# A change to a kernel

A Trainium2 kernel in Tile. Each change is traced through the code before it is run; then its result is given, and at the end why.

## The inputs

From the reference program:

~~~python
kernel_name = 'mk_gnn_resnorm_d4_gnn_r32_a3ec62'
~~~

The reference program's inputs, by name, type and shape:

~~~text
x: float32 [3125, 128]
src: int32 [100000]
dst: int32 [100000]
edge_attr_3: float32 [100000, 3]
edge_type_500: int32 [100000]
edge_type_8: int32 [100000]
node_type_4: int32 [3125]
L0_gnn_z: float32 [500, 64]
L0_gnn_Wc_w: float32 [192, 128]
L0_gnn_P_w: float32 [320, 128]
L0_gnn_y_w: float32 [128, 8]
L0_gnn_residual_weight: float32 [1]
L1_gnn_W1: float32 [128, 128]
L1_gnn_b1: float32 [128]
L1_gnn_W2: float32 [128, 128]
L1_gnn_b2: float32 [128]
L2_gnn_Wq: float32 [128, 128]
L2_gnn_Wk: float32 [128, 128]
L2_gnn_Wv: float32 [128, 128]
L2_gnn_We: float32 [3, 4]
L2_gnn_Wo: float32 [128, 128]
L2_gnn_bo: float32 [128]
L2_gnn_Wm: float32 [256, 128]
L2_gnn_bm: float32 [128]
L3_gnn_W_Q: float32 [4, 128, 128]
L3_gnn_W_K: float32 [4, 128, 128]
L3_gnn_W_V: float32 [4, 128, 128]
L3_gnn_W_edge: float32 [8, 128, 128]
L3_gnn_mu: float32 [8]
~~~

## The kernel

This version passes the check below. Parts that the changes do not touch are left out, as marked.

~~~python
from contextlib import ExitStack
import concourse.bass as bass
import concourse.tile as tile
from concourse import mybir
from concourse.masks import make_identity
from concourse._compat import with_exitstack
F32 = mybir.dt.float32
F16 = mybir.dt.float16
BF16 = mybir.dt.bfloat16
I32 = mybir.dt.int32
AF = mybir.ActivationFunctionType
OP = mybir.AluOpType
AX = mybir.AxisListType
PSUM = bass.MemoryType.PSUM
DRAM = bass.MemoryType.DRAM
P = 128
N = 3125
NT = 25
NP = NT * P
E = 100000
# ... lines 21 to 24 left out
W = 8
D = 128
# ... lines 27 to 29 left out
NET = 8
H = 8
R = 64
HC = 2 * D + H
# ... lines 34 to 36 left out
CAP = [57, 42, 40, 39, 38, 37, 36, 35, 35, 34, 33, 33, 32, 31, 31, 30, 30, 29, 28, 28, 27, 26, 25, 24, 21]
assert len(CAP) == NT
OFF = [sum(CAP[:t]) for t in range(NT + 1)]
NS = OFF[NT]
PW = 6
ETAIL = 128
# ... lines 43 to 51 left out
def chunks(t):
    return [(s, min(W, CAP[t] - s)) for s in range(0, CAP[t], W)]
def segments(t):
    cs = chunks(t)
    n = -(-len(cs) // 3)
    runs = [cs[i * len(cs) // n:(i + 1) * len(cs) // n] for i in range(n)]
    return [(run[0][0], sum(run[-1]), run) for run in runs]
def runs(t):
    n = (3 * CAP[t] + 2 * W) // (4 * W)
    k, part = CAP[t] // W, CAP[t] % W
    rest = [part] * (part > 0) + [W] * (k - n)
    k = n + len(rest)
    cs, s = [], 0
    for i in range(k):
        mult = (i + 1) * n // k > i * n // k
        w = W if mult else rest.pop(0)
        cs.append((s, w, mult))
        s += w
    m = -(-k // 3)
    return [cs[i * k // m:(i + 1) * k // m] for i in range(m)]
@with_exitstack
def tile_gnn(ctx, tc, a, out):
    nc = tc.nc
    V, A, G, T = nc.vector, nc.scalar, nc.gpsimd, nc.tensor
    const = ctx.enter_context(tc.tile_pool(name="const", bufs=1))
    dram = ctx.enter_context(tc.tile_pool(name="dram", bufs=1, space=DRAM))
    late = ctx.enter_context(tc.tile_pool(name="late", bufs=1))
    early = ExitStack()
    slots = early.enter_context(tc.tile_pool(name="slots", bufs=1))
# ... lines 81 to 104 left out
    before = const.tile([P, SUP * P], BF16, name="before")
# ... lines 106 to 209 left out
    def edge_table(key, unsorted, payload, between):
        table = dram.tile([E + ETAIL, PW], I32, name="edge_table")
        keep = const.tile([P, NT, 4], F32, name="order_sb_d")
        with tc.tile_pool(name="key_d", bufs=1) as kp, tc.tile_pool(name="kw_d", bufs=3) as kw, \
                tc.tile_pool(name="kps_d", bufs=1, space=PSUM) as ps:
# ... lines 215 to 231 left out
            run = kp.tile([P, NT + 1, P], BF16, name="run")
# ... lines 233 to 241 left out
            total = kp.tile([P, P], F32, name="total")
# ... lines 243 to 251 left out
                at = kw.tile([P, 4, P], F32, name="at")
# ... lines 253 to 278 left out
            for t in range(NT):
                put = kw.tile([P, NT, 4], F32, name="put")
# ... lines 281 to 284 left out
            with tc.If(unsorted > 0):
# ... lines 286 to 288 left out
                def put(c, pos):
                    unordered("edge_table", scatter(table, pos, payload[:, c, :], bounds_check=E - 1,
                                                    oob_is_err=False), "places differ")
# ... lines 292 to 310 left out
    V.tensor_scalar(yw8, yw, 0.8, None, op0=OP.mult)
    zq = slots.tile([P, NK, 4 * R], BF16, name="zq")
    G.memset(zq[:, :, 3 * R:], 0.0)
    def tables(tp, ps):
        yw2 = tp.tile([P, H], F32, name="yw2", bufs=1)
        V.tensor_scalar(yw2, yw, 0.2, None, op0=OP.mult)
# ... lines 317 to 325 left out
        def table(src, n, width, w, dst, parts=None):
            for r in range(0, dst.shape[0], P):
                k = min(P, n - r)
                xt = tp.tile([P, width], F32, name=f"xt{width}")
                if k < P:
                    G.memset(xt, 0.0)
                nc.sync.dma_start(xt[:k], src[r:r + k])
                xps = ps.tile([P, P], F32, name="xps", tag="ohT_ps")
                T.transpose(xps[:width], xt, ident)
                xT = tp.tile([P, P], F32, name="xT")
                A.activation(xT[:width], xps[:width], AF.Copy)
                hps = ps.tile([P, HC], F32, name="hps", tag="look", bufs=2)
                T.matmul(hps, xT[:width], w, start=True, stop=True)
                h = tp.tile([P, HC + R], F32, name="h")
                A.activation(h[:, :HC], hps, AF.Copy)
                if parts is not None:
                    V.tensor_copy(h[:, HC:], xt)
                    rest = tp.tile([P, R], F32, name="rest")
                    for i in range(3):
                        p = parts[:, r // P, i * R:(i + 1) * R]
                        V.tensor_copy(p, xt if i == 0 else rest)
                        if i < 2:
                            V.tensor_sub(rest, xt if i == 0 else rest, p)
                nc.sync.dma_start(dst[r:r + P], h[:, :dst.shape[1]])
        table(a["L0_gnn_z"], NREL, R, zw[:R], z_tab, zq)
        table(a["x"], N, D, w0[:, D:D + HC], h_tab)
    with tc.tile_pool(name="edges", bufs=1) as ep:
# ... lines 353 to 388 left out
        with tc.tile_pool(name="fallp", bufs=1, space=PSUM) as ps:
# ... lines 390 to 411 left out
    od = Order("d", order_d)
# ... lines 413 to 418 left out
    with tc.tile_pool(name="overp", bufs=1, space=PSUM) as ps:
# ... lines 420 to 423 left out
        V.tensor_scalar(rounds, rounds0, 3, None, op0=OP.arith_shift_right)
# ... lines 425 to 431 left out
    with tc.tile_pool(name="srcp", bufs=1) as sp, tc.tile_pool(name="srcq", bufs=2, space=PSUM) as ps:
# ... lines 433 to 442 left out
            live = sp.tile([P, max(CAP)], F32, name="live", bufs=2)
# ... lines 444 to 449 left out
        V.tensor_scalar(rel, rel, float(PADREL), None, op0=OP.add)
        V.tensor_scalar(srcs, srcs, float(NP), None, op0=OP.add)
        digit = sp.tile([P, NS], I32, name="digit")
        V.tensor_scalar(digit, srcs, 127, None, op0=OP.bitwise_and)
        V.tensor_scalar(srclo, digit, 1.0, None, op0=OP.add)
        V.tensor_scalar(digit, srcs, 7, None, op0=OP.arith_shift_right)
# ... lines 456 to 479 left out
    def count_up(pool, ps):
        up = ps.tile([P, P, 2], BF16, name="c_up")
        of = up.rearrange("p d s -> p (d s)")
        ri = pool.tile([P, 1], I32, name="c_ri")
        V.tensor_copy(ri, rowid)
        V.tensor_scalar(ri, ri, 1, None, op0=OP.arith_shift_right)
# ... lines 486 to 492 left out
    def one_hots(to, nums, n, up, of=P):
# ... lines 494 to 498 left out
    def counts(t, cp, ps, up):
# ... lines 500 to 508 left out
        V.tensor_tensor_scan(inc, oh, oh, 0.0, op0=OP.add, op1=OP.max)
# ... lines 510 to 535 left out
        for s0 in range(0, n, SG):
# ... lines 537 to 549 left out
            for s in range(k):
                T.matmul(perm, ohb[:, s // 2, :, s % 2], oha[:, s // 2, :, :, s % 2], start=(s0 + s == 0),
                         stop=(s0 + s == n - 1))
        ends = cp.tile([P, 2, NAX + NAX % 2], BF16, name="c_ends")
        V.tensor_scalar(ends[:, 0, :NA], perm[:, :NA], -1.0, None, op0=OP.add)
        A.activation(ends[:, 1, :NA], perm[:, NA:], AF.Copy)
        cs = cp.tile([P, NP], BF16, name="c_sb")
        for c in range(NCW):
# ... lines 558 to 572 left out
            A.activation(cs[:, c * CW:c * CW + w], cps[:, :w], AF.Copy)
# ... lines 574 to 582 left out
    def behind(pool, body):
        cur = pool.tile([P, NT], F32, name="cur", bufs=1)
        V.tensor_add(cur, od.start, caps)
        left = pool.tile([P, NT], F32, name="left", bufs=1)
        V.tensor_sub(left, od.deg, caps)
        trips = nc.values_load(rounds, min_val=0, max_val=E)
        with tc.For_i(0, trips, 1):
            live = pool.tile([P, NT], F32, name="live")
            V.tensor_scalar(live, left, 0.0, None, op0=OP.is_gt)
# ... lines 592 to 595 left out
            for t in range(NT):
# ... lines 597 to 599 left out
                V.tensor_scalar(mk, slotid[:, :W], left[:, t:t + 1], NEG, op0=OP.is_ge, op1=OP.mult)
                on = pool.tile([P, W], F32, name="on")
                V.tensor_scalar(on, slotid[:, :W], left[:, t:t + 1], None, op0=OP.is_lt)
                rl = pool.tile([P, W], I32, name="rl")
                V.scalar_tensor_tensor(rl, pl[:, :, 1], float(-PADREL), on, op0=OP.add, op1=OP.mult)
                V.tensor_scalar(rl, rl, float(PADREL), None, op0=OP.add)
                body(t, pl, mk, rl)
            V.tensor_scalar(cur, cur, float(W), None, op0=OP.add)
            V.tensor_scalar(left, left, float(-W), None, op0=OP.add)
    def softmax(pool, lg, n, heads, m, l, ex=None):
        corr, rest = weights(pool, lg, n, heads, m, l, ex)
        rest()
        return corr
    def weights(pool, lg, n, heads, m, l, ex=None):
        ex = lg if ex is None else ex
        mx = pool.tile([P, heads], F32, name="mx")
        V.tensor_reduce(mx, lg.rearrange("p s h -> p h s"), AX.X, OP.max)
        mn = pool.tile([P, heads], F32, name="mn")
        V.tensor_max(mn, m, mx)
        corr = pool.tile([P, heads], F32, name="corr")
        V.tensor_sub(corr, m, mn)
        V.tensor_sub(lg, lg, mn.unsqueeze(1).to_broadcast([P, n, heads]))
        A.activation(ex, lg, AF.Exp)
        A.activation(corr, corr, AF.Exp)
        def rest():
            V.tensor_copy(m, mn)
            sm = pool.tile([P, heads], F32, name="sm")
            V.tensor_reduce(sm, ex.rearrange("p s h -> p h s"), AX.X, OP.add)
            V.tensor_mul(l, l, corr)
            V.tensor_add(l, l, sm)
        return corr, rest
    def faded(acc, corr, heads):
        acch = acc.rearrange("p (h d) -> p h d", h=heads)
        V.tensor_mul(acch, acch, corr.unsqueeze(2).to_broadcast([P, heads, D // heads]))
    def transposed(pool, ps, x, name, tag="tp"):
# ... lines 635 to 637 left out
        A.activation(xT, tp, AF.Copy)
        return xT
    def layernorm(pool, dst, y, t):
# ... lines 641 to 646 left out
        A.activation(sd, sd, AF.Sqrt)
# ... lines 648 to 656 left out
    def put(table, o, t, rows):
        unordered(f"rows_{table.name}", scatter(table, o.ids(t), rows), "nodes differ")
    x1_tab = dram.tile([NP, D], F32, name="x1_tab")
    xq_tab = dram.tile([NP, 2 * D], F32, name="xq_tab")
    kv_tab = dram.tile([NP, 2 * D], F32, name="kv_tab")
    ktv_tab = dram.tile([NP, NET * 2 * D], F32, name="ktv_tab")
    u_tab = dram.tile([P, NT * 3 * D], BF16, name="u_tab")
    sums_tab = dram.tile([NP, D + R], F32, name="sums_tab")
    with tc.tile_pool(name="l0", bufs=2) as wp, tc.tile_pool(name="l0s", bufs=1) as sp, \
            tc.tile_pool(name="l0p", bufs=2, space=PSUM) as ps, tc.tile_pool(name="l0q", bufs=1, space=PSUM) as ps1, \
# ... lines 667 to 673 left out
        gates = sp.tile([1, 2 * sum(len(run) for t in range(NT) for run in runs(t))], F32, name="gates")
# ... lines 675 to 677 left out
        nc.sync.dma_start(sums_tab.rearrange("(t p) d -> p t d", p=P),
                          nosum.unsqueeze(1).to_broadcast([P, NT, D + R]))
# ... lines 680 to 683 left out
        def own(t):
            x = wp.tile([P, D], F32, name="x", bufs=3)
            G.memset(x, 0.0)
            gather(x, a["x"], od.ids(t), bounds_check=N - 1, oob_is_err=False)
            return x
        def prologue(t, x):
# ... lines 690 to 693 left out
            A.activation(hw, pw, AF.Copy)
            hq = wp.tile([P, 3, D], BF16, name="hq")
            A.activation(hq[:, 0, :], pw[:, :D], AF.Copy)
            hrest = wp.tile([P, D], F32, name="hrest")
            V.tensor_sub(hrest, pw[:, :D], hq[:, 0, :])
            A.activation(hq[:, 1, :], hrest, AF.Copy)
            V.tensor_sub(hq[:, 2, :], hrest, hq[:, 1, :])
            return hw, hq
        def argument(hq, k):
            pre = ps.tile([P, 4, P], F32, name="pre")
            for i in range(3):
                T.matmul(pre[:, :k], hq[:, i, :], identb.unsqueeze(1).to_broadcast([P, k, P]), start=(i == 0),
                         stop=False)
            return pre
        def logits(pre, k, lg_ps, g=None):
            low = wp.tile([P, 4, P], F32, name="low")
            A.activation(low[:, :k], pre[:, :k], AF.Relu)
            if g is not None:
                A.activation(gates[:1, g:g + 1], low[:1, 0, :1], AF.Copy)
            for s in range(k):
                T.matmul(lg_ps[:, s, :], low[:, s, :], yw8, start=True, stop=True)
        def halved(v, n, last=None):
            while n > 2:
# ... lines 717 to 719 left out
            if n == 2:
                V.tensor_add(v[:, 0] if last is None else last, v[:, 0], v[:, 1])
        def held(rows, g):
            if g is not None and g >= LEAD:
                G.tensor_copy(rows[:1, :, 0], gates[:1, g - LEAD:g - LEAD + 1].to_broadcast([1, rows.shape[1]]))
        def gathered(hq, idx, rl, n, za, lg_ps, g=None):
            hs = wp.tile([P, W, HC], F32, name="hs", bufs=8)
            zs = wp.tile([P, W, HC + R], F32, name="zs")
            for s in range(n):
                if s % 4 == 0:
                    held(hs[:, s:min(s + 4, n)], None if g is None else g + s // 4)
                gather(hs[:, s, :], h_tab, idx(s))
                gather(zs[:, s, :], z_tab, rl[:, s:s + 1])
            V.tensor_add(hs[:, :n], hs[:, :n], zs[:, :n, :HC])
            halved(zs[:, :, HC:], n)
            V.tensor_add(za, za, zs[:, 0, HC:])
            for s0 in range(0, n, 4):
                k = min(4, n - s0)
                pre = argument(hq, k)
                for s in range(k):
                    T.matmul(pre[:, s, :], hs[:, s0 + s, :D], ident, start=False, stop=(s == k - 1))
                logits(pre, k, lg_ps[:, s0:s0 + k], None if g is None else g + s0 // 4)
# ... lines 742 to 749 stand in the diff
                              .to_broadcast([P, n * P]))
            ohs = []
            for i in range(NK):
                oh = wp.tile([P, W * P], BF16, name="oh", bufs=NK + 2)
                V.tensor_scalar(oh[:, :n * P], rb[:, :n * P], relid[:, i:i + 1], None, op0=OP.is_equal)
                ohs.append(oh)
            zT = wp.tile([P, W * P], F32, name="zT")
            for s0 in range(0, n, 4):
                k = min(4, n - s0)
                cols = slice(s0 * P, (s0 + k) * P)
# ... lines 760 to 764 left out
                A.activation(zT[:, cols], zps, AF.Copy)
                pre = argument(hq, k)
                T.matmul(pre[:, :k], zw[:, :D], zT[:, cols], start=False, stop=False)
                for s in range(k):
                    T.matmul(pre[:, s, :], hs[:, s0 + s, :D], ident, start=False, stop=(s == k - 1))
                logits(pre, k, lg_ps[:, s0:s0 + k], g + s0 // 4)
            for s0 in range(0, n, 3):
                k = min(3, n - s0)
                t_ps = ps1.tile([P, 3, HC - D], F32, name="t_ps")
                for s in range(k):
                    T.matmul(t_ps[:, s, :], zT[:, (s0 + s) * P:(s0 + s + 1) * P], zw[:, D:], start=True, stop=True)
                V.tensor_add(hs[:, s0:s0 + k, D:], hs[:, s0:s0 + k, D:], t_ps[:, :k])
            assert n == W
# ... lines 778 to 780 left out
            halved(zh, W // 2, zbT if first else None)
            if not first:
                V.tensor_add(zbT, zbT, zh[:, 0])
            return hs
        def masked(lg_ps, hss, n, mk):
            lg = wp.tile([P, max(CAP), H], F32, name="lgs")
            for s0, w, hs in hss:
                V.tensor_add(lg[:, s0:s0 + w], lg_ps[:, s0:s0 + w], hs[:, :w, 2 * D:])
            V.tensor_add(lg[:, :n], lg[:, :n], mk.unsqueeze(2).to_broadcast([P, n, H]))
            return lg
        def spread(ac, hs, ex, n):
            val = hs[:, :n, D:2 * D]
            valh = val.rearrange("p s (h d) -> p s h d", h=H)
            V.tensor_tensor(valh, valh, ex.unsqueeze(3).to_broadcast([P, n, H, D // H]), op=OP.mult)
            halved(hs[:, :, D:2 * D], n)
            V.tensor_add(ac, ac, hs[:, 0, D:2 * D])
        def behind0(t, pl, mk, rl):
            _, hq = prologue(t, own(t))
            ac, za, az = sums_of(t)
            lg_ps = ps1.tile([P, max(CAP), H], F32, name="lg")
            hs = gathered(hq, lambda s: pl[:, s, 0:1], rl, W, za, lg_ps)
            lg = masked(lg_ps, [(0, W, hs)], W, mk)
            corr = softmax(wp, lg[:, :W], W, H, m[:, t, :], l[:, t, :])
            faded(ac, corr, H)
            spread(ac, hs, lg[:, :W], W)
# ... lines 806 to 808 left out
        def all_counts():
            for t in range(NT):
                yield from counts(t, cp, ps1, up)
        steps = all_counts()
        n_steps = sum(4 + -(-CAP[t] // SG) + NCW for t in range(NT))
        done = 0.0
        def close(t, x, hw, ac, za, zbT):
# ... lines 816 to 818 left out
            A.activation(zaT, zaT_ps[:R], AF.Copy)
# ... lines 820 to 823 left out
            V.tensor_scalar(zb, zb_ps, od.rdeg[:, t:t + 1], None, op0=OP.mult)
# ... lines 825 to 837 left out
            A.activation(mf[:, 1:, :], mf[:, 1:, :], AF.Exp)
            V.tensor_mul(l[:, t, :], l[:, t, :], mf[:, 2, :])
            V.tensor_add(l[:, t, :], l[:, t, :], mf[:, 1, :])
            rl = wp.tile([P, H], F32, name="rcl")
            V.reciprocal(rl, l[:, t, :])
            V.tensor_mul(mf[:, 1:, :], mf[:, 1:, :], rl.unsqueeze(1).to_broadcast([P, 2, H]))
            def heads(ap):
                return ap.rearrange("p (h d) -> p h d", h=H)
            ts = self_[:, D:]
            V.tensor_mul(heads(ac), heads(ac), mf[:, 2, :].unsqueeze(2).to_broadcast([P, H, D // H]))
            V.tensor_mul(heads(ts), heads(ts), mf[:, 1, :].unsqueeze(2).to_broadcast([P, H, D // H]))
            V.tensor_add(ac, ac, ts)
            V.scalar_tensor_tensor(ac, x, rw, ac, op0=OP.mult, op1=OP.add)
            V.scalar_tensor_tensor(ac, ac, 0.2, ac, op0=OP.mult, op1=OP.max)
            has = wp.tile([P, 2], F32, name="has")
            V.tensor_scalar(has[:, 0:1], od.deg[:, t:t + 1], 0.0, None, op0=OP.is_gt)
            V.tensor_scalar(has[:, 1:2], od.deg[:, t:t + 1], 0.0, 1.0, op0=OP.is_le, op1=OP.add)
# ... lines 855 to 863 stand in the diff
            u3 = wp.tile([P, 3, D], BF16, name="u3")
            A.activation(u3[:, 0, :], u_ps, AF.Copy)
            rest = wp.tile([P, D], F32, name="rest")
            V.tensor_sub(rest, u_ps, u3[:, 0, :])
            V.tensor_copy(u3[:, 1, :], rest)
            V.tensor_sub(u3[:, 2, :], rest, u3[:, 1, :])
# ... lines 870 to 876 stand in the diff
                owed.pop(0)()
# ... lines 878 to 894 stand in the diff
                        unset = False
                    else:
# ... lines 897 to 902 stand in the diff
                    while done > 0:
                        next(steps, None)
                        done -= 1
                s0, s1 = run[0][0], sum(run[-1][:2])
                with tc.high_priority(offset=AHEAD):
                    lg = masked(lg_ps[:, s0:s1], hss, s1 - s0, mask[:, OFF[t] + s0:OFF[t] + s1])
                    corr, rest = weights(wp, lg[:, :s1 - s0], s1 - s0, H, m[:, t, :], l[:, t, :])
                    faded(ac, corr, H)
                    rest()
                for q, w, hs in hss:
# ... lines 913 to 918 stand in the diff
    bias = mid.tile([P, NS, H2], F32, name="bias")
    idx3 = mid.tile([P, NS], I32, name="idx3")
    we = row_of(mid, a["L2_gnn_We"].rearrange("k h -> (k h)"), 3 * H2, "we")
    with ExitStack() as ctx1, tc.tile_pool(name="l1", bufs=2) as wp, tc.tile_pool(name="l1s", bufs=1) as sp:
        u1 = sp.tile([P, NT, 3, D], BF16, name="u1")
        nc.sync.dma_start(u1, u_tab.rearrange("p (t k d) -> p t k d", t=NT, k=3))
        more = sp.tile([P, 1], F32, name="more")
        V.tensor_reduce(more, crowd, AX.X, OP.max)
        V.tensor_scalar(more, more, 0.0, None, op0=OP.is_gt)
# ... lines 928 to 930 left out
        V.tensor_add(generali, more[0:1, :], roundf)
        general = nc.values_load(generali, min_val=0, max_val=E)
        rows = sp.tile([1, 1], I32, name="rows")
        sums = sp.tile([P, NP], F32, name="sums")
        G.memset(sums, 0.0)
        with tc.If(general > 0):
            with tc.tile_pool(name="l1g", bufs=1) as gp, tc.tile_pool(name="l1gp", bufs=1, space=PSUM) as ps:
# ... lines 938 to 942 left out
                V.tensor_reduce(mostd, od.deg, AX.X, OP.max)
                T.transpose(mostp, mostd.to_broadcast([P, P]), ident)
                mosti = gp.tile([1, 1], I32, name="mosti")
                V.tensor_reduce(mosti, mostp[0:1, :], AX.X, OP.max)
                V.tensor_scalar(mosti, mosti, float(W - 1), None, op0=OP.add)
                V.tensor_scalar(rows, mosti, 3, None, op0=OP.arith_shift_right)
                trips = nc.values_load(rows, min_val=0, max_val=E)
                yg = [ps.tile([P, CW], F32, name=f"yg{c}") for c in range(NCW)]
                for t in range(NT):
# ... lines 952 to 954 left out
                    V.tensor_copy(cur, od.start[:, t:t + 1])
                    left = gp.tile([P, 1], F32, name="left")
                    V.tensor_copy(left, od.deg[:, t:t + 1])
                    with tc.For_i(0, trips, 1):
                        live = gp.tile([P, 1], F32, name="live1")
                        V.tensor_scalar(live, left, 0.0, None, op0=OP.is_gt)
# ... lines 961 to 966 left out
                        on = gp.tile([P, W], F32, name="on")
                        V.tensor_scalar(on, slotid[:, :W], left, None, op0=OP.is_lt)
                        at = gp.tile([P, W], F32, name="at")
# ... lines 970 to 974 left out
                        V.tensor_scalar(left, left, float(-W), None, op0=OP.add)
# ... lines 976 to 989 left out
        ps1 = ctx1.enter_context(tc.tile_pool(name="l1p", bufs=1, space=PSUM))
# ... lines 991 to 995 left out
        for i, k in enumerate("qkv"):
            nc.sync.dma_start(wqkv2[:, i * D:(i + 1) * D], a[f"L2_gnn_W{k}"])
        deg1 = sp.tile([P, NT], F32, name="deg1")
        V.tensor_scalar(deg1, outdeg, 1.0, None, op0=OP.max)
# ... lines 1000 to 1008 left out
        nc.sync.dma_start(xn, x1_tab.rearrange("(t p) d -> p t d", p=P))
        with tc.tile_pool(name="l1pay", bufs=1) as pp:
# ... lines 1011 to 1013 left out
            for h in range(H2):
                for k in range(3):
                    V.scalar_tensor_tensor(bias[:, :, h], pays.bitcast(F32)[:, :, 3 + k],
                                           we[:, k * H2 + h:k * H2 + h + 1], mask if k == 0 else bias[:, :, h],
                                           op0=OP.mult, op1=OP.add)
        for c in range(NCW):
# ... lines 1020 to 1029 left out
            A.activation(hT[:, :w], hT[:, :w], AF.Relu)
            for i in range(w // P):
# ... lines 1032 to 1043 left out
                kv = wp.tile([P, 2 * D], F32, name="kv")
                A.activation(kv, p_ps[:, D:], AF.Copy)
                nc.sync.dma_start(kv_tab[j * P:(j + 1) * P], kv)
# ... lines 1047 to 1053 left out
    def query(ps, q, scale):
        qp = ps.tile([P, D], F32, name="qp", bufs=2)
        A.activation(qp, q, AF.Copy, scale=scale)
        return qp
    def keyed(kv, qp, n):
        k = kv[:, :n, :D]
        V.tensor_mul(k, k, qp.unsqueeze(1).to_broadcast([P, n, D]))
    def scored(kv, n, heads, lg):
        V.tensor_reduce(lg, kv[:, :n, :D].rearrange("p s (h d) -> p s h d", h=heads), AX.X, OP.add)
    def weighed(kv, n, heads, ex):
        v = kv[:, :n, D:].rearrange("p s (h d) -> p s h d", h=heads)
        V.tensor_tensor(v, v, ex.unsqueeze(3).to_broadcast([P, n, heads, D // heads]), op=OP.mult)
    def summed(pool, kv, n):
        u = pool.tile([P, D], F32, name="u", bufs=3)
        V.tensor_reduce(u, kv[:, :n, D:].rearrange("p s d -> p d s"), AX.X, OP.add)
        return u
    def least(pool, lg, heads):
        mx = pool.tile([P, heads], F32, name="mx")
        V.tensor_reduce(mx, lg.rearrange("p s h -> p h s"), AX.X, OP.min)
        return mx
    def merged(pool, lg, n, heads, m, l, ex):
        mx = least(pool, lg, heads)
        mn = pool.tile([P, heads], F32, name="mn")
        V.tensor_tensor(mn, m, mx, op=OP.min)
        corr = pool.tile([P, heads], F32, name="corr")
        V.tensor_sub(corr, mn, m)
        V.tensor_sub(lg, lg, mn.unsqueeze(1).to_broadcast([P, n, heads]))
        A.activation(ex, lg, AF.Exp, scale=-1.0)
        A.activation(corr, corr, AF.Exp)
        V.tensor_copy(m, mn)
        sm = pool.tile([P, heads], F32, name="sm")
        V.tensor_reduce(sm, ex.rearrange("p s h -> p h s"), AX.X, OP.add)
        V.tensor_mul(l, l, corr)
        V.tensor_add(l, l, sm)
        return corr
# ... lines 1089 to 1103 stand in the diff
        V.tensor_scalar(dst, y, mv[:, 0:1], rs, op0=OP.subtract, op1=OP.mult)
    class Lanes:
        def __init__(self):
            self.now, self.lanes = 0, {k: [] for k in LANES}
        def add(self, lane, steps, wait=0):
            self.lanes[lane].append([steps, self.now + wait])
        def busy(self):
            return any(self.lanes.values())
        def slot(self):
            self.now += 1
            for lane in self.lanes.values():
                if lane and self.now > lane[0][1]:
                    wait = next(lane[0][0], None)
                    if wait is None:
                        lane.pop(0)
                    else:
                        lane[0][1] = self.now + wait
    class Group:
        def __init__(self, k, t, run, lg):
            self.k, self.t, self.run, self.lg = k, t, run, lg
            self.s0, self.s1 = run[0][0], sum(run[-1])
            self.n, self.o = self.s1 - self.s0, OFF[t] + self.s0
            self.kvs, self.open, self.left, self.begun = [], True, len(run), 0
    def passes(pool, heads, groups, rows, chain, faded_in, added, finished):
        lanes, ready = Lanes(), []
        def opened(g, ex):
            for (c0, w), kv in zip(g.run, g.kvs):
                ready.append((g, kv, w, ex[:, c0 - g.s0:c0 - g.s0 + w]))
# ... lines 1132 to 1137 stand in the diff
                while g.open:
                    yield 0
                finished(lanes, g.t)
            yield 0
        def beat(key=None, score=None):
            part = ready.pop(0) if ready else None
            if key:
                key()
# ... lines 1146 to 1175 stand in the diff
        weT = we.rearrange("p (k h) -> p h k", k=3)
        m = sp.tile([P, NT, H2], F32, name="m")
        V.memset(m, -LOW)
        ml = sp.tile([P, NT, H2], F32, name="ml")
        l = sp.tile([P, NT, H2], F32, name="l")
        V.memset(l, 0.0)
        V.memset(accb, 0.0)
# ... lines 1183 to 1189 stand in the diff
        def query2(t):
# ... lines 1191 to 1197 stand in the diff
            V.tensor_tensor(eb, pl.bitcast(F32)[:, :, 3:6].unsqueeze(2).to_broadcast([P, W, H2, 3]),
                            weT.unsqueeze(1).to_broadcast([P, W, H2, 3]), op=OP.mult)
            ebs = sp.tile([P, W, H2], F32, name="ebs")
            V.tensor_reduce(ebs, eb, AX.X, OP.add)
# ... lines 1202 to 1208 stand in the diff
            V.tensor_add(accb[:, t, :], accb[:, t, :], summed(wp, kv, W))
        behind(wp, behind2)
        wo = load(sp, a["L2_gnn_Wo"], "wo")
        bo = sp.tile([P, 1], F32, name="bo")
        nc.sync.dma_start(bo, a["L2_gnn_bo"].rearrange("(p o) -> p o", o=1))
        wm = sp.tile([P, 2, D], F32, name="wm")
        nc.sync.dma_start(wm, a["L2_gnn_Wm"].rearrange("(k p) o -> p k o", p=P))
        bm = row_of(sp, a["L2_gnn_bm"], D, "bm")
        NTY = 4
        wqkv = sp.tile([P, NTY, 3 * D], F32, name="wqkv")
        for i, k in enumerate("QKV"):
            nc.sync.dma_start(wqkv[:, :, i * D:(i + 1) * D], a[f"L3_gnn_W_{k}"].rearrange("t i o -> i t o"))
        wed = sp.tile([P, NET, D], F32, name="wed")
        nc.sync.dma_start(wed, a["L3_gnn_W_edge"].rearrange("t i o -> i t o"))
        mu = row_of(sp, a["L3_gnn_mu"], NET, "mu")
        V.tensor_scalar(mu, mu, D ** -0.5, None, op0=OP.mult)
        is_t = sp.tile([P, NTY, NT], F32, name="is_t")
        for k in range(NTY):
            V.tensor_scalar(is_t[:, k, :], od.type, float(k), None, op0=OP.is_equal)
        def closing(t, scale):
            an = wp.tile([P, D], F32, name="an")
# ... lines 1230 to 1271 stand in the diff
                T.matmul(e_ps, kT, wed[:, e0:e0 + 4, :], start=True, stop=True)
# ... lines 1273 to 1279 stand in the diff
                yield 0
            out_rows(t, rows)
        def put3(t, rows):
            put(ktv_tab, od, t, rows.rearrange("p e f -> p (e f)"))
# ... lines 1284 to 1345 stand in the diff
        qps = {0: query2(0)}
        tops = {t: m[:, t, :] for t in range(NT)}
        def main2(g, c0, w):
            kv = rows2(lambda s: srcx[:, OFF[g.t] + c0 + s:OFF[g.t] + c0 + s + 1], w)
            if c0 == 0 and g.t + 1 < NT:
                qps[g.t + 1] = query2(g.t + 1)
            return kv, qps[g.t]
        with tc.manual_schedule(engines=ORDERED):
            passes(wp, H2, groups2(), main2, chain2, fade2, add2, finished2)
        mx = sp.tile([P, 1], F32, name="mx_all")
        V.tensor_reduce(mx, ml, AX.XY, OP.min)
        mt = ps1.tile([P, P], F32, name="tp")
        T.transpose(mt, mx.to_broadcast([P, P]), ident)
        top = sp.tile([P, 1], F32, name="top")
        V.tensor_reduce(top, mt, AX.X, OP.min)
        f = sp.tile([P, NT, H2], F32, name="f")
        A.activation(f, ml, AF.Exp, scale=-1.0, bias=top)
        has2 = sp.tile([P, NT, H2], F32, name="has2")
        V.tensor_scalar(has2, l, 0.0, None, op0=OP.is_gt)
        V.tensor_mul(l, l, f)
        few = sp.tile([P, NT, H2], F32, name="few")
        V.scalar_tensor_tensor(few, l, 1e-12, has2, op0=OP.is_lt, op1=OP.mult)
        few1 = sp.tile([P, 1], F32, name="few1")
        V.tensor_reduce(few1, few, AX.XY, OP.add)
        few_ps = ps1.tile([1, 1], F32, name="few_ps", tag="tp")
        T.matmul(few_ps, few1, ones[:, :1], start=True, stop=True)
        fewi = sp.tile([1, 1], I32, name="fewi")
        V.tensor_copy(fewi, few_ps)
        again = nc.values_load(fewi, min_val=0, max_val=NP * H2)
        with tc.If(again > 0):
            V.tensor_scalar(l, l, 1e-12, None, op0=OP.max)
            rl2 = sp.tile([P, NT, H2], F32, name="rl2")
# ... lines 1378 to 1386 stand in the diff
                    pass
    with tc.tile_pool(name="l3", bufs=2) as wp, tc.tile_pool(name="l3s", bufs=1) as sp, \
            tc.tile_pool(name="l3p", bufs=1, space=PSUM) as ps1:
        ktv = ktv_tab.rearrange("n (e f) -> (n e) f", e=NET)
        m = sp.tile([P, NT, 1], F32, name="m")
        V.memset(m, 1e9)
# ... lines 1393 to 1395 left out
        def rows3(idx, n):
            kv = wp.tile([P, W, 2 * D], F32, name="kv", bufs=14)
            for s in range(n):
                gather(kv[:, s, :], ktv, idx(s))
            return kv
        def query3(t):
            return query(ps1, qb[:, t, :], -1.0)
        def behind3(t, pl, mk, rl):
            kv = rows3(lambda s: pl[:, s, 2:3], W)
            lg = wp.tile([P, max(CAP), 1], F32, name="lg", bufs=3)[:, :W]
            keyed(kv, query3(t), W)
            scored(kv, W, 1, lg)
            V.tensor_sub(lg[:, :, 0], lg[:, :, 0], mk)
            ex = ps1.tile([P, max(CAP), 1], F32, name="ex", bufs=3)[:, :W]
            corr = merged(wp, lg, W, 1, m[:, t, :], l[:, t, :], ex)
            faded(accb[:, t, :], corr, 1)
            weighed(kv, W, 1, ex)
            V.tensor_add(accb[:, t, :], accb[:, t, :], summed(wp, kv, W))
        behind(wp, behind3)
        def chain3(g, lanes, opened, older):
# ... lines 1416 to 1419 left out
            mx = least(wp, g.lg[:, :n], 1)
            yield 0
            mn = wp.tile([P, 1], F32, name="mn")
            V.tensor_tensor(mn, m[:, t, :], mx, op=OP.min)
            yield 0
            while older(g):
                yield 0
            ex = ps1.tile([P, max(CAP), 1], F32, name="ex", bufs=3)[:, :n]
            corr = wp.tile([P, 1], F32, name="corr3", bufs=3)
            sm = wp.tile([P, 1], F32, name="sm")
            A.activation(ex[:, :, 0], lg, AF.Exp, scale=-1.0, bias=mn, accum_out=sm)
            A.activation(corr, m[:, t, :], AF.Exp, scale=-1.0, bias=mn)
            yield 0
            g.corr = corr
            opened(g, ex)
            def total():
                V.scalar_tensor_tensor(l[:, t, :], l[:, t, :], corr, sm, op0=OP.mult, op1=OP.add)
                yield 0
                V.tensor_scalar(l[:, t, :], l[:, t, :], 1e-10, None, op0=OP.add)
                yield 0
                V.reciprocal(l[:, t, :], l[:, t, :])
                g.open = False
            lanes.add("total", total(), 1)
        def add3(g, u, first):
            ac = accb[:, g.t, :]
            if first:
                V.scalar_tensor_tensor(ac, ac, g.corr, u, op0=OP.mult, op1=OP.add)
            else:
                V.tensor_add(ac, ac, u)
        def put_out(t, o):
            unordered("out", scatter(out, od.ids(t), o, bounds_check=N - 1, oob_is_err=False), "nodes differ")
            yield 0
        def finished3(lanes, t):
            def steps():
                y = wp.tile([P, D], F32, name="y")
                V.scalar_tensor_tensor(y, accb[:, t, :], l[:, t, :], xb[:, t, :], op0=OP.mult, op1=OP.add)
                yield 0
                o = wp.tile([P, D], F32, name="o", bufs=4)
                yield from normed(wp, o, y, t)
                lanes.add("put", put_out(t, o), 20)
            lanes.add("close", steps())
        def groups3():
            for t in range(NT):
                g = Group(t, t, chunks(t), wp.tile([P, max(CAP), 1], F32, name="lg", bufs=3))
                g.last = True
                yield g
        qps = {0: query3(0)}
        def main3(g, c0, w):
            kv = rows3(lambda s: idx3[:, OFF[g.t] + c0 + s:OFF[g.t] + c0 + s + 1], w)
            if c0 == 0 and g.t + 1 < NT:
                qps[g.t + 1] = query3(g.t + 1)
            return kv, qps[g.t]
        with tc.manual_schedule(engines=ORDERED):
            passes(wp, 1, groups3(), main3, chain3, lambda g: None, add3, finished3)
def kernel(**inputs):
    import numpy as np
    import concourse.bacc as bacc
    from concourse.bass_utils import run_bass_kernel_spmd
# ... lines 1478 to 1487 left out
~~~

## The check

Each version is built for the chip and then run in the instruction-level simulator with its race detector on. The run must end, and the outputs must be finite and agree with the reference within bounds. A version can fail by a data race, a semaphore race, a deadlock, NaN or inf, wrong values, a read of memory that it has not written, or a refusal by the build. The simulator fills memory that was never written with NaN and refuses most reads of bytes that still belong to an earlier tile. Tile gives a tile its slot at its first write; tiles of one tag take their slots in the order in which the code first writes them, while other ready work may be reordered; a deadlock over slots is found when the kernel is built.

## Change 1, to the kernel above

~~~diff
--- before.py
+++ after.py
@@ -742,8 +742,9 @@
             return hs
         def multiplied(hq, o, n, zbT, first, lg_ps, g):
             hs = wp.tile([P, W, HC], F32, name="hs", bufs=8)
-            held(hs, g)
             for s in range(n):
+                if s % 4 == 0:
+                    held(hs[:, s:min(s + 4, n)], g + s // 4)
                 gather(hs[:, s, :], h_tab, srcx[:, o + s:o + s + 1])
             rb = wp.tile([P, W * P], F16, name="rb")
             nc.sync.dma_start(rb[:, :n * P], rel_tab[o:o + n].rearrange("(o s) p -> o (s p)", o=1)
@@ -855,9 +856,9 @@
             V.tensor_scalar(ac, ac, has[:, 0:1], None, op0=OP.mult)
             y = wp.tile([P, D], F32, name="y")
             V.scalar_tensor_tensor(y, x, has[:, 1:2], ac, op0=OP.mult, op1=OP.add)
-            x1 = wp.tile([P, D], F32, name="x1")
+            x1 = wp.tile([P, D], F32, name="x1", bufs=3)
             layernorm(wp, x1, y, t)
-            put(x1_tab, od, t, x1)
+            finished.append((t, x1))
             x1T = transposed(wp, ps1, x1, "xT", "misc")
             u_ps = ps1.tile([P, D], F32, name="u_ps", tag="misc")
             T.matmul(u_ps, x1T, w1T, start=True, stop=True)
@@ -870,7 +871,11 @@
             nc.sync.dma_start(u_tab[:, t * 3 * D:(t + 1) * 3 * D], u3.rearrange("p k d -> p (k d)"))
         x1st = own(0)
         ahead = x1st, prologue(0, x1st)
-        owed = []
+        owed, finished = [], []
+        def put_rows(keep):
+            while len(finished) > keep:
+                k, rows = finished.pop(0)
+                put(x1_tab, od, k, rows)
         g = 0
         def pay_some(parts):
             for _ in range(-(-len(owed) // parts) if owed else 0):
@@ -878,17 +883,17 @@
         for t in range(NT):
             n = CAP[t]
             x, (hw, hq) = ahead
-            if t + 1 < NT:
-                x_next = own(t + 1)
             ac, za, _ = sums_of(t)
             lg_ps = ps1.tile([P, max(CAP), H], F32, name="lg")
             zbT = wp.tile([P, P], F32, name="zbT")
             unset = True
-            for run in runs(t):
+            runs_t = runs(t)
+            for run in runs_t:
                 hss = []
                 for i, (s0, w, mult) in enumerate(run):
                     o = OFF[t] + s0
                     if s0 + w == n and t + 1 < NT:
+                        x_next = own(t + 1)
                         ahead = x_next, prologue(t + 1, x_next)
                     if mult:
                         hs = multiplied(hq, o, w, zbT, unset, lg_ps[:, s0:s0 + w], g)
@@ -897,6 +902,8 @@
                         hs = gathered(hq, lambda s: srcx[:, o + s:o + s + 1], rel[:, o:o + w], w, za,
                                       lg_ps[:, s0:s0 + w], g)
                     g += -(-w // 4)
+                    if run is runs_t[-1]:
+                        put_rows(1)
                     hss.append((s0 - run[0][0], w, hs))
                     pay_some(len(run) - i if len(runs(t)) > 1 else max(1, len(run) - 1 - i))
                     done += n_steps * w / NS
@@ -913,6 +920,7 @@
                     owed.append(lambda ac=ac, hs=hs, lg=lg, q=q, w=w: spread(ac, hs, lg[:, q:q + w], w))
             owed.append(lambda t=t, x=x, hw=hw, ac=ac, za=za, zbT=zbT: close(t, x, hw, ac, za, zbT))
         pay_some(1)
+        put_rows(0)
     early.close()
     H2 = 4
     mid = ctx.enter_context(tc.tile_pool(name="mid", bufs=1))
@@ -1089,15 +1097,15 @@
     def normed(pool, dst, y, t):
         st = pool.tile([P, 6], F32, name="bn_st")
         V.bn_stats(st, y)
-        yield 0
+        yield 1
         mv = pool.tile([P, 2], F32, name="bn_mv")
         V.bn_aggr(mv, st)
         sd = pool.tile([P, 1], F32, name="bn_sd")
         A.activation(sd, mv[:, 1:2], AF.Sqrt, bias=eps)
-        yield 1
+        yield 2
         rs = pool.tile([P, 1], F32, name="bn_rs")
         V.reciprocal(rs, sd)
-        yield 0
+        yield 1
         if t == NT - 1:
             V.tensor_mul(rs, rs, real)
             yield 0
@@ -1132,6 +1140,8 @@
         def older(g):
             return any(r[0].k < g.k - 1 for r in ready)
         def add_up(g, u, first):
+            if first and faded_in(g):
+                yield 1
             added(g, u, first)
             g.left -= 1
             if not g.left and g.last:
@@ -1146,30 +1156,35 @@
             lanes.slot()
             if part:
                 g, kv, w, ex = part
-                first = g.left == len(g.run)
-                assert first or g.left == len(g.run) - g.begun
+                first = not g.begun
+                assert first or g.left == len(g.run) - g.begun or g.begun <= len(g.run)
                 g.begun += 1
                 weighed(kv, w, heads, ex)
-                if first:
-                    faded_in(g)
             lanes.slot()
+            if behind_a:
+                behind_a.pop(0)()
             if score:
-                score()
-                lanes.slot()
+                behind_a.append(score)
+            lanes.slot()
+            if behind_b:
+                behind_b.pop(0)()
             if part:
-                u = summed(pool, kv, w)
-                lanes.add("sum", add_up(g, u, first), 1)
+                behind_b.append(lambda: lanes.add("sum", add_up(g, summed(pool, kv, w), first), 1))
             lanes.slot()
+        behind_a, behind_b = [], []
         for g in groups:
             for c0, w in g.run:
                 kv, qp = rows(g, c0, w)
                 g.kvs.append(kv)
-                beat(lambda: keyed(kv, qp, w), lambda: scored(kv, w, heads, g.lg[:, c0 - g.s0:c0 - g.s0 + w]))
-            lanes.add("chain", chain(g, lanes, opened, older))
-        while lanes.busy() or ready:
+                def score(g=g, c0=c0, w=w, kv=kv):
+                    scored(kv, w, heads, g.lg[:, c0 - g.s0:c0 - g.s0 + w])
+                    if c0 == g.run[-1][0]:
+                        lanes.add("chain", chain(g, lanes, opened, older), 1)
+                beat(lambda: keyed(kv, qp, w), score)
+        while lanes.busy() or ready or behind_a or behind_b:
             beat()
         return lanes
-    LANES = ("sum", "chain", "total", "close", "table", "put")
+    LANES = ("sum", "chain", "total", "close", "closed", "table", "rows", "put")
     ORDERED = {mybir.EngineType.DVE, mybir.EngineType.Activation}
     with tc.tile_pool(name="l2", bufs=2) as wp, tc.tile_pool(name="l2s", bufs=1) as sp, \
             tc.tile_pool(name="l2p", bufs=1, space=PSUM) as ps1:
@@ -1183,7 +1198,7 @@
         for t in range(NT):
             gather(xqb[:, t, :], xq_tab, od.ids(t))
         def rows2(idx, n):
-            kv = wp.tile([P, W, 2 * D], F32, name="kv", bufs=10)
+            kv = wp.tile([P, W, 2 * D], F32, name="kv", bufs=12)
             for s in range(n):
                 gather(kv[:, s, :], kv_tab, idx(s))
             return kv
@@ -1191,7 +1206,7 @@
             return query(ps1, qb[:, t, :], -(D // H2) ** -0.5)
         def behind2(t, pl, mk, rl):
             kv = rows2(lambda s: pl[:, s, 0:1], W)
-            lg = wp.tile([P, 3 * W, H2], F32, name="lg", bufs=3)[:, :W]
+            lg = wp.tile([P, 3 * W + 1, H2], F32, name="lg", bufs=3)[:, :W]
             keyed(kv, query2(t), W)
             scored(kv, W, H2, lg)
             eb = sp.tile([P, W, H2, 3], F32, name="eb")
@@ -1202,7 +1217,7 @@
             V.tensor_add(ebs, ebs, mk.unsqueeze(2).to_broadcast([P, W, H2]))
             V.tensor_sub(lg, lg, ebs)
             V.scalar_tensor_tensor(lg, lg, 0.2, lg, op0=OP.mult, op1=OP.min)
-            ex = ps1.tile([P, 3 * W, H2], F32, name="ex", bufs=2)[:, :W]
+            ex = ps1.tile([P, 3 * W + 1, H2], F32, name="ex", bufs=2)[:, :W]
             corr = merged(wp, lg, W, H2, m[:, t, :], l[:, t, :], ex)
             faded(accb[:, t, :], corr, H2)
             weighed(kv, W, H2, ex)
@@ -1230,42 +1245,47 @@
             V.tensor_tensor(an.rearrange("p (h d) -> p h d", h=H2),
                             accb[:, t, :].rearrange("p (h d) -> p h d", h=H2),
                             scale.unsqueeze(2).to_broadcast([P, H2, D // H2]), op=OP.mult)
+            yield 1
             aT = transposed(wp, ps1, an, "aT")
             o_ps = ps1.tile([P, P], F32, name="o_ps", tag="dense")
             T.matmul(o_ps, wo, aT, start=True, stop=True)
+            yield 2
             oT = wp.tile([P, P], F32, name="oT")
             A.activation(oT, o_ps, AF.Identity, bias=bo)
             xT = transposed(wp, ps1, xb[:, t, :], "xT")
             h_ps = ps1.tile([P, D], F32, name="h_ps", tag="dense")
             T.matmul(h_ps, xT, wm[:, 0, :], start=True, stop=False)
             T.matmul(h_ps, oT, wm[:, 1, :], start=False, stop=True)
-            yield 2
+            return h_ps
+        def closed(t, h_ps):
             y = wp.tile([P, D], F32, name="y")
             V.tensor_add(y, h_ps, bm)
-            yield 0
+            yield 1
             V.scalar_tensor_tensor(y, y, 0.0, xb[:, t, :], op0=OP.max, op1=OP.add)
-            yield 0
+            yield 1
             yield from normed(wp, xb[:, t, :], y, t)
         def masks(t):
-            of = wp.tile([P, NTY, P], F32, name="of")
+            of = wp.tile([P, NTY, P], F32, name="of", bufs=1)
             for k in range(NTY):
                 V.tensor_scalar(of[:, k, :], ident, is_t[:, k, t:t + 1], None, op0=OP.mult)
                 yield 0
             return of
-        def table3(t, of, out_rows):
+        def typed(t, of):
             xk_ps = ps1.tile([P, NTY, P], F32, name="xk_ps", tag="t3", bufs=2)
             T.matmul(xk_ps, xb[:, t, :], of, start=True, stop=True)
-            yield 0
+            yield 2
             xkT = wp.tile([P, NTY, P], F32, name="xkT", bufs=1)
             A.activation(xkT, xk_ps, AF.Copy)
             p_ps = ps1.tile([P, 3 * D], F32, name="p_ps", tag="t3", bufs=2)
             for k in range(NTY):
                 T.matmul(p_ps, xkT[:, k, :], wqkv[:, k, :], start=(k == 0), stop=(k == NTY - 1))
-            yield 1
+            yield 3
             qkv = wp.tile([P, 3 * D], F32, name="qkv")
             A.activation(qkv, p_ps, AF.Copy)
+            return qkv
+        def table3(t, qkv, out_rows):
             kT = transposed(wp, ps1, qkv[:, D:2 * D], "kT")
-            rows = wp.tile([P, NET, 2 * D], F32, name="rows")
+            rows = wp.tile([P, NET, 2 * D], F32, name="rows", bufs=1)
             es = []
             for e0 in range(0, NET, 4):
                 e_ps = ps1.tile([P, 4, D], F32, name="e_ps", tag="t3", bufs=2)
@@ -1273,7 +1293,7 @@
                 es.append(e_ps)
             A.activation(rows[:, :, D:], qkv[:, 2 * D:].unsqueeze(1).to_broadcast([P, NET, D]), AF.Copy)
             V.tensor_copy(qb[:, t, :], qkv[:, :D])
-            yield 1
+            yield 2
             for i, e_ps in enumerate(es):
                 V.tensor_mul(rows[:, 4 * i:4 * i + 4, :D], e_ps,
                              mu[:, 4 * i:4 * i + 4].unsqueeze(2).to_broadcast([P, 4, D]))
@@ -1284,62 +1304,61 @@
             yield 0
         def chain2(g, lanes, opened, older):
             n, t = g.n, g.t
-            lg = g.lg[:, :n]
+            lg, all_ = g.lg[:, :n], g.lg[:, :n + 1]
             V.tensor_sub(lg, lg, bias[:, g.o:g.o + n])
-            yield 0
+            V.tensor_copy(g.lg[:, n, :], tops[t])
+            yield 1
             V.scalar_tensor_tensor(lg, lg, 0.2, lg, op0=OP.mult, op1=OP.min)
-            yield 0
-            mx = least(wp, lg, H2)
-            yield 0
+            yield 1
             mn = ml[:, t, :] if g.last else wp.tile([P, H2], F32, name="mn")
-            V.tensor_tensor(mn, tops[t], mx, op=OP.min)
-            yield 0
-            corr = wp.tile([P, H2], F32, name="corr3", bufs=3)
-            V.tensor_sub(corr, mn, tops[t])
+            V.tensor_reduce(mn, all_.rearrange("p s h -> p h s"), AX.X, OP.min)
             tops[t] = mn
-            yield 0
+            yield 1
             while older(g):
                 yield 0
-            V.tensor_sub(lg, lg, mn.unsqueeze(1).to_broadcast([P, n, H2]))
-            ex = ps1.tile([P, 3 * W, H2], F32, name="ex", bufs=2)[:, :n]
-            A.activation(corr, corr, AF.Exp)
-            A.activation(ex, lg, AF.Exp, scale=-1.0)
-            yield 0
-            g.corr = corr
+            V.tensor_sub(all_, all_, mn.unsqueeze(1).to_broadcast([P, n + 1, H2]))
+            ex = ps1.tile([P, 3 * W + 1, H2], F32, name="ex", bufs=2)[:, :n + 1]
+            A.activation(ex, all_, AF.Exp, scale=-1.0)
+            yield 2
+            corr = g.corr = ex[:, n, :]
             opened(g, ex)
             def total():
                 sm = wp.tile([P, H2], F32, name="sm")
-                V.tensor_reduce(sm, ex.rearrange("p s h -> p h s"), AX.X, OP.add)
-                yield 0
+                V.tensor_reduce(sm, ex[:, :n].rearrange("p s h -> p h s"), AX.X, OP.add)
                 V.tensor_mul(l[:, t, :], l[:, t, :], corr)
-                yield 0
+                yield 1
                 V.tensor_add(l[:, t, :], l[:, t, :], sm)
                 g.open = False
             lanes.add("total", total(), 1)
         def fade2(g):
             faded(accb[:, g.t, :], g.corr, H2)
+            return True
         def add2(g, u, first):
             V.tensor_add(accb[:, g.t, :], accb[:, g.t, :], u)
         def finished2(lanes, t):
             def out_rows(t, rows):
-                lanes.add("put", put3(t, rows), 16)
+                lanes.add("put", put3(t, rows), 8)
             def steps():
                 rl = wp.tile([P, H2], F32, name="rl")
                 V.tensor_scalar(rl, l[:, t, :], 1e-12, None, op0=OP.max)
-                yield 0
+                yield 1
                 V.reciprocal(rl, rl)
-                yield 0
-                yield from closing(t, rl)
-                lanes.add("table", table())
+                yield 1
+                h_ps = yield from closing(t, rl)
+                lanes.add("closed", more(h_ps), 3)
+            def more(h_ps):
+                yield from closed(t, h_ps)
+                lanes.add("table", table(), 1)
             def table():
                 of = yield from masks(t)
-                yield from table3(t, of, out_rows)
-            lanes.add("close", steps())
+                qkv = yield from typed(t, of)
+                lanes.add("rows", table3(t, qkv, out_rows), 1)
+            lanes.add("close", steps(), 1)
         def groups2():
             k = 0
             for t in range(NT):
                 for s0, s1, run in segments(t):
-                    g = Group(k, t, run, wp.tile([P, 3 * W, H2], F32, name="lg", bufs=3))
+                    g = Group(k, t, run, wp.tile([P, 3 * W + 1, H2], F32, name="lg", bufs=3))
                     g.last = s1 == CAP[t]
                     k += 1
                     yield g
@@ -1378,9 +1397,11 @@
             V.reciprocal(rl2, l)
             V.tensor_mul(f, f, rl2)
             def anew(t):
-                yield from closing(t, f[:, t, :])
+                h_ps = yield from closing(t, f[:, t, :])
+                yield from closed(t, h_ps)
                 of = yield from masks(t)
-                yield from table3(t, of, lambda t, rows: list(put3(t, rows)))
+                qkv = yield from typed(t, of)
+                yield from table3(t, qkv, lambda t, rows: list(put3(t, rows)))
             for t in range(NT):
                 gather(xqb[:, t, :], xq_tab, od.ids(t))
                 for _ in anew(t):
~~~

### Trace

1. The hunks in order.
 - `multiplied`: `held` is applied per four slots of `hs`, with gate index `g + s // 4`.
 - `close`: `x1` gets bufs=3 and its scatter goes through `finished`/`put_rows`.
 - Tile loop: `own(t + 1)` moves to the last chunk, `runs_t` is introduced, and `put_rows(1)`/`put_rows(0)` are added.
 - `normed`: longer yields.
 - `passes`: `faded_in` moves into `add_up`. Scoring lags one beat (`behind_a`), summing lags one beat (`behind_b`), and the chain is added after the last score. New lanes `closed` and `rows` appear.
 - `kv` goes from 10 to 12 bufs, and `lg`/`ex` become `3 * W + 1` rows.
 - `closing` is split into `closing`/`closed`, and `table3` into `typed`/`table3`. `of` and `rows` get bufs=1.
 - `chain2` puts the old top in row n and has longer yields. `finished2` and `anew` follow the split.

2. Gates. Could `gates[g + 1 - LEAD]` be read before its write? LEAD is in a left-out line. `gathered` already uses `g + s // 4` with both halves for w > 4, the same distance, and `logits(..., g + s0 // 4)` in `multiplied` writes both entries. With n = 8 the slices are hs[:, 0:4] and hs[:, 4:8], each touched before its own gathers. GpSimd writes SBUF only. Nothing new is demanded of LEAD.

3. `x1`. `close(t-1)` is paid in the first run of tile t. In the last run, `put_rows(1)` leaves one entry before `pay_some`. At t=0 the list is empty. In a one-run tile it is trimmed to one and then grows to two. With several runs it is two at most before trimming. Three slots cover that, and `put_rows(0)` empties the list after `pay_some(1)` has paid close(24). All 25 scatters are issued.

4. `x`. Its three slots hold t-1 (until its close), t and t+1. The last chunk always meets `s0 + w == n`, so `x_next` exists before `prologue` uses it.

5. New operands in layer 2. `ex` has at most (24+1)*4*4 = 400 bytes, within a bank. `corr = ex[:, n, :]` is PSUM read by VectorE in `faded`, with `accb` in the other operand. `weighed` reads `ex` from PSUM and `kv` from SBUF. Each has one PSUM tensor input, which is what the Trainium skill allows on its PSUM page. Row n of `lg` is written by `V.tensor_copy(g.lg[:, n, :], tops[t])` before the reduce. `tops[t] = mn` comes after. The values agree: exp(-(m_old - mn)) is the old corr.

6. Lane timing. `slot` runs only the head of each lane, and `yield w` resumes w+1 slots later. A beat now calls `lanes.slot()` four times. For `chain2` with its first step at slot s: subtract and copy at s, leaky step at s+2, reduce at s+4, older check and Exp at s+6, `opened` and end at s+9. The next chain in the lane can first step at s+10. One group therefore occupies the chain lane for 10 slots.

7. Arrival rate. Does a group bring 10 slots? A group of r chunks gives 4r slots. Chunk counts: CAP 57 gives 8, split 2,3,3. CAP 42 gives 6, split 3,3. CAPs 40 to 33 give 5, split 2,3: 20 slots for 20 of service, so lag stays at 0 or 2. CAPs 32 down to 25 (t=12 to 22, eleven tiles) give 4, split `[i*4//2]` into 2,2: 16 slots per tile against 20 of service. Each of these 22 groups adds 2 slots of lag. Nothing in `passes` slows the group loop when the chain lane is behind: `for g in groups` calls `rows` and `beat` regardless.

8. What does the lag hold? Let B be the beat of the last key of group k. Its last score is popped from `behind_a` in B+1 between slots 2 and 3, and the chain is added with wait 1, so s = slot 4 of B+1. With no lag the Exp is 6 slots later: B+3, slot 2. Group k+3 takes the `lg` slot of group k (bufs=3). Its first key is at B+5 (groups k+1 and k+2 take four beats), and its first `scored`, the first write of that tile, falls in B+6 between slots 2 and 3. So the Exp of k must be traced by B+6 slot 2, which is 12 slots of lag at most.

9. Trips by hand over the 2,2 stretch: group 1 has lag 2, group 2 has 4, group 6 has 12, group 7 has 14. Group 7 (first group of t=15) traces its subtract and Exp at B+6 slot 4, after `scored` of group 10 in B+6. The loop is still far from its end: group 10 belongs to t=16.

10. Is that a wait cycle or only a delay? `scored` is `V.tensor_reduce(lg, ...)` on VectorE. It writes group 10's `lg`, whose slot is free only when group 7's last reader, `A.activation(ex, all_, ...)`, is done. That needs `V.tensor_sub(all_, all_, mn...)`, also VectorE and later in code order. The stretch stands under `tc.manual_schedule(engines=ORDERED)` with ORDERED = DVE and Activation. Both VectorE instructions are thus held in code order, the first waiting on the second. Nothing lets the subtract pass `scored`. What `manual_schedule` does is taken from its name and set of engines.

11. Was this already so before? The old chain had yields of 0: Exp at s+5, end at s+6, next chain at s+7, against 8 slots for a two-chunk group. No lag grew. The change made the service 10.

12. The other queue behind the same lag: `kv` has 12 slots. A chunk is summed about 8 or 9 beats after its key without lag, so lag of some four beats also has `keyed` wait on a kv slot that a later `summed` frees. `lg` is met earlier or at about the same place, with the same outcome.

13. The remaining places. `h_ps` in tag "dense" is read by `closed` four slots or more after its matmul, while the next `o_ps` is a tile later. `rows` with bufs=1 and `of` with bufs=1 are used once per 16 slots. `finished` inside `passes` is its own parameter and does not clash with the layer-0 list. Nothing fails here before the build meets step 10.

14. Weighing: layer 0 and the new operands close. The chain lane takes 10 slots for 8 in the eleven tiles of two two-chunk groups, and the third slot of `lg` runs out around t=15 or t=16, whatever the hardware timing. The cycle is fixed by code order, so the build should find it. The forecast is a deadlock; the residual doubt is how strictly the manual schedule keeps code order.

Verdict before the run: it deadlocks (chance of passing: 17 in 100).

### Result

The version deadlocked.

~~~text
DeadlockException: Deadlock detected!
Tile kv_45658 (needed by I-45661, InstDMACopy from kernel.py::84) is waiting for a slot of tag 'kv' (without tag= or offset=, a tile's tag is its name) of pool 'l2' (bufs=12); all of that tag's slots are held by kv_45071, kv_45124, kv_45174, kv_45217, kv_45273, kv_45328, kv_45362, kv_45417, kv_45460, kv_45514, kv_45566, kv_45611.
Tile lg_45459 (needed by I-45550, InstTensorReduce from kernel.py::1070) is waiting for a slot of tag 'lg' (without tag= or offset=, a tile's tag is its name) of pool 'l2' (bufs=3); all of that tag's slots are held by lg_45173, lg_45272, lg_45361.
If the tiles on a line above must be live at the same time, raise bufs= for their tag or give some of them another tag.
  line 1506, in kernel: with tile.TileContext(nc) as tc:
~~~

## Trying a fix

Steps 6 to 10 found it: I-45550, a `scored` reduction, needs lg_45459 while lg_45173, lg_45272 and lg_45361 hold the three slots; kv_45658 with its 12 holders is stuck behind that. The repair must bring `chain2` down to 8 slots, since extra buffers only postpone growing lag.

~~~diff
--- before.py
+++ after.py
@@ -1314,5 +1314,5 @@
             V.tensor_reduce(mn, all_.rearrange("p s h -> p h s"), AX.X, OP.min)
             tops[t] = mn
-            yield 1
+            yield 0
             while older(g):
                 yield 0
@@ -1320,5 +1320,5 @@
             ex = ps1.tile([P, 3 * W + 1, H2], F32, name="ex", bufs=2)[:, :n + 1]
             A.activation(ex, all_, AF.Exp, scale=-1.0)
-            yield 2
+            yield 1
             corr = g.corr = ex[:, n, :]
             opened(g, ex)
~~~

The Exp now falls at s+5 and `opened` at s+7, so the next chain can start at s+8, exactly when a two-chunk group arrives, and lag stays at zero. About eight `kv` tiles are live. The tight place is `ex` with bufs=2: `fade2` of group k-2 lands in the same slot as the Exp of group k, but the lane `sum` runs first. Layer 0 and the later run remain unproven by this build. Chance of passing: 71 in 100.

The patched version passed the check.

The build and the simulated run confirm that 8 slots of service suffice; the patched version was not run on a chip. It cures the fault and keeps all of the change but two slots of spacing, one before the Exp and one before `opened`. "only postpone growing lag" is too strong, since 22 groups add 44 slots at most; a slower feed would also do, so "must" is too.

## Why change 1 failed

The deciding rule is that a lane held for longer than its groups take to arrive falls behind, and that a tile waits for a slot which later instructions of the same ordered engine free. The slot wait comes from the message, the counts from the code. Before the change `chain2` held its lane for 7 slots against 8, so no lag grew and three `lg` slots were enough.

On a chip. The build stops while the instructions are being ordered, so no program exists and nothing reaches a chip.

The trace in hindsight. The forecast was right. Steps 6 to 10 decided it, and their counts hold.

Step 12 is false in "summed about 8 or 9 beats after its key": without lag it is 7 or 8. The `kv` wait does appear in the message, but the patched version keeps bufs=12.

Step 13 is false in "used once per 16 slots": the last two tiles have three chunks, so 12.

Step 10 took the strictness of `manual_schedule` from its name, a guess that the result bears out. Step 2 rested on the left-out LEAD. The message does not show the tile index t=15 or t=16.

To carry over. When yields are lengthened in a one-at-a-time lane under a fixed engine order, compare slots of service per group with slots fed per group over the smallest repeated groups, and carry the lag forward until it meets the `bufs` of the tile the lane frees.
